# A change to a kernel

A Trainium2 kernel in raw Bass. Each change is traced through the code before it is run; then its result is given, and at the end why.

## The inputs

From the reference program:

~~~python
kernel_name = 'mk_adj_preln_d2_adj_r2_21fa0e'
~~~

The reference program's inputs, by name, type and shape:

~~~text
x: float32 [64, 128, 256]
adj: int32 [64, 128, 128]
L0_gnn_W1: float32 [256, 512]
L0_gnn_att_src1: float32 [4, 128]
L0_gnn_att_dst1: float32 [4, 128]
L0_gnn_b1: float32 [512]
L0_gnn_W2: float32 [512, 256]
L0_gnn_att_src2: float32 [1, 256]
L0_gnn_att_dst2: float32 [1, 256]
L0_gnn_b2: float32 [256]
L1_gnn_weights: float32 [2, 256, 256]
L1_gnn_bias: float32 [16, 256]
~~~

## The kernel

This version passes the check below. Lines that stand in the diff are not repeated here, as marked.

~~~python
import concourse.bass as bass
from concourse import mybir
from contextlib import ExitStack
def gat_graphconv_block(
    nc: bass.Bass,
    x: bass.AP,
    adj: bass.AP,
    W1: bass.AP,
    att_src1: bass.AP,
    att_dst1: bass.AP,
    b1: bass.AP,
    W2: bass.AP,
    att_src2: bass.AP,
    att_dst2: bass.AP,
    b2: bass.AP,
    W3: bass.AP,
    label_bias: bass.AP,
    out: bass.AP,
):
    F32 = mybir.dt.float32
    F32R = mybir.dt.float32r
    BF16 = mybir.dt.bfloat16
    I32 = mybir.dt.int32
    ALU = mybir.AluOpType
    ACT = mybir.ActivationFunctionType
    AX = mybir.AxisListType
    G, N, D = x.shape
    H, FH = att_src1.shape
    HF = H * FH
    KD = D // 128
    KH = HF // 128
    HALF = HF // 2
    C1 = HALF + 4
    C2 = D + 2
    SLOPE = 0.2
    EPS = 1e-5
    NEG = -float(2 ** 32)
# ... lines 38 to 43 stand in the diff
    adj_v = adj.rearrange("g s d -> s g d")
    def row_of(h):
# ... lines 46 to 66 stand in the diff
        def pb(name, shape):
            return ctx.enter_context(nc.psum_tensor(name, shape, F32))
# ... lines 69 to 75 stand in the diff
        n0_all = sb("n0_all", [128, G])
        w1_hi = sb("w1_hi", [128, KD, 2, C1], F32R)
        w1_lo = sb("w1_lo", [128, KD, 2, C1], F32R)
        w2_hi = sb("w2_hi", [128, KH, C2], F32R)
        w2_lo = sb("w2_lo", [128, KH, C2], F32R)
        w3_hi = sb("w3_hi", [128, KD, D], F32R)
        w3_lo = sb("w3_lo", [128, KD, D], F32R)
        b1_bc = sb("b1_bc", [128, HF])
        b2_bc = sb("b2_bc", [128, D])
        ident = sb("ident", [128, 128])
        ident_bf = sb("ident_bf", [128, 128], BF16)
        off_diag = sb("off_diag", [128, 128], BF16)
        sel_src1 = sb("sel_src1", [RW, H, 128], F32R)
        sel_dst1 = sb("sel_dst1", [RW, H, 128], F32R)
        sel_src2 = sb("sel_src2", [RW, 128], F32R)
        sel_dst2 = sb("sel_dst2", [RW, 128], F32R)
        label_rows = sb("label_rows", [RW, D], F32R)
        minus_half = sb("minus_half", [128, 2])
        eps_col = sb("eps_col", [128, 2])
        staged = [G * D]
        def stage(*shape):
            size = 1
            for n in shape:
                size *= n
            staged[0] -= size
            names = "abc"[:len(shape)]
            return x_all[:, staged[0]:staged[0] + size].rearrange(
                f"p ({' '.join(names)}) -> p {' '.join(names)}", **dict(zip(names, shape)))
        w1_f = stage(KD, HF)
        w2_f = stage(KH, D)
        w3_f = stage(2, KD * D).rearrange("p j (k i) -> p j k i", k=KD)
        w1_cat = stage(KD, 2 * C1).rearrange("p k (a n) -> p k a n", a=2)
        w2_cat = stage(KH, C2)
        att1_bc = stage(2, HF)
        att2_bc = stage(2, D)
        w_att = stage(1, HF)[:, 0, :]
        lab = stage(2, D)[0:1]
        lab_f = stage(2, D)[0:1]
        assert staged[0] >= (AHEAD + 2) * 2 * D
        fold = sb("fold", [RW, 8])
        lab_parts = sb("lab_parts", [1, 4, D], F32R)
        hn = two("hn", [128, D])
        hT_hi = two("hT_hi", [128, KD, 128], F32R)
        hT_f = two("hT_f", [128, KD, 128])
        hT_lo = two("hT_lo", [128, KD, 128], F32R)
        xl = two("xl", [128, HF])
        ab1 = two("ab1", [128, CW], F32R)
        rows1 = two("rows1", [RW, 128], F32R)
        L1 = two("L1", [128, H, 128])
        nmax1 = two("nmax1", [128, H])
        sum1 = two("sum1", [128, H])
        rsum1 = two("rsum1", [128, H])
        P1 = two("P1", [128, H, 128])
        PT1 = two("PT1", [128, H, 128])
        elu_e = two("elu_e", [128, HF])
        h1 = two("h1", [128, HF])
        h1_hi = two("h1_hi", [128, KH, 128], F32R)
# ... lines 133 to 139 stand in the diff
        rsum2 = two("rsum2", [128, 1])
        P2 = two("P2", [128, 128])
        PT2 = two("PT2", [128, 128])
        h2n = two("h2n", [128, D])
        h2T_hi = two("h2T_hi", [128, KD, 128], F32R)
        h2T_f = two("h2T_f", [128, KD, 128])
        h2T_lo = two("h2T_lo", [128, KD, 128], F32R)
        bn1 = sb("bn1", [128, 2, 6])
        mv1 = sb("mv1", [128, 2, 2])
        ve1 = sb("ve1", [128, 2])
        rstd1 = sb("rstd1", [128, 2])
        bn2 = sb("bn2", [128, 6])
        mv2 = two("mv2", [128, 2])
        ve2 = sb("ve2", [128, 1])
        rstd2 = sb("rstd2", [128, 1])
# ... lines 155 to 170 stand in the diff
        s_xl1, s_ab1hi, s_ab1, s_xlsb = sem("xl1"), sem("ab1hi"), sem("ab1_done"), sem("xl_sb")
        s_R1, s_rows1, s_z1, s_sc1, s_max1, s_exp1, s_rsum1, s_P1 = (
            sem(n) for n in ("R1", "rows1_sb", "z1", "scaled1", "max1", "exp1", "rsum1_done", "P1_done"))
        s_PT, s_PT1, s_attn1, s_E, s_elu_a, s_h1, s_h1hi, s_h1lo = (
            sem(n) for n in ("PT", "PT1_sb", "attn1", "elu_exp", "elu_a", "h1_done", "h1hi", "h1lo"))
        s_xl2, s_ab2hi, s_n0col, s_ab2, s_xl2sb = sem("xl2"), sem("ab2hi"), sem("n0col"), sem("ab2_done"), sem("xl2_sb")
        s_R2, s_rows2, s_z2, s_sc2, s_max2, s_exp2, s_rsum2, s_P2 = (
            sem(n) for n in ("R2", "rows2_sb", "z2", "scaled2", "max2", "exp2", "rsum2_done", "P2_done"))
        s_P2T, s_PT2, s_attn2, s_x2, s_bn2, s_mv2, s_rs2a, s_rs2, s_h2n = (
            sem(n) for n in ("P2T", "PT2_sb", "attn2", "x2", "bn2_done", "mv2_done", "rs2a", "rs2", "h2n_done"))
        s_T2, s_h2hi, s_h2lo, s_fin, s_out, s_stored = (
            sem(n) for n in ("T2", "h2hi", "h2lo", "final", "out_done", "stored"))
        block = ctx.enter_context(nc.Block())
        def of_graph(tile, g, width, graphs=1):
            return tile[:, bass.ds(g * width, graphs * width)]
# ... lines 186 to 210 stand in the diff
            pool.memset(ident[:, :], 0.0).then_inc(s_ident, 1)
            pool.memset(off_diag[:, :], NEG).then_inc(s_ident, 1)
            pool.memset(minus_half[:, :], -0.5).then_inc(s_ident, 1)
            pool.memset(eps_col[:, :], EPS).then_inc(s_ident, 1)
            pool.wait_ge(s_ident, 4)
            pool.affine_select(out=ident[:, :], in_=ident[:, :], compare_op=ALU.not_equal, fill=1.0,
                               base=0, pattern=[[-1, 128]], channel_multiplier=1).then_inc(s_ident, 1)
# ... lines 218 to 224 stand in the diff
                pool.wait_ge(s_rs1a, g + 2)
                pool.tensor_tensor(rstd1[:, :], ve1[:, :], minus_half[:, :], ALU.pow).then_inc(s_rs1, 2)
            def split_h1(g, p):
                pool.wait_ge(s_h1hi, g + 1)
                pool.tensor_tensor(h1_lo[p][:, :, :].rearrange("p a b -> p (a b)"), h1[p][:, :],
                                   h1_hi[p][:, :, :].rearrange("p a b -> p (a b)").bitcast(F32),
# ... lines 231 to 261 stand in the diff
                pair = of_graph(mask_all, g, N, 2).rearrange("p (g d) -> p g d", g=2)
                pool.tensor_tensor(pair, pair, off_diag[:, :].unsqueeze(1).broadcast_to([128, 2, 128]),
                                   ALU.mult).then_inc(s_mask, 2)
            def add_bias2(g, p):
                pool.wait_ge(s_ident, 6)
# ... lines 267 to 274 stand in the diff
            for j, a in enumerate((att_src1, att_dst1)):
                act.dma_start(att1_bc[:, j, :], a.rearrange("h f -> (h f)").unsqueeze(0).broadcast_to([128, HF])).then_inc(s_w1dma, 16)
            act.dma_start(b1_bc[:, :], b1.unsqueeze(0).broadcast_to([128, HF])).then_inc(s_w1dma, 16)
            act.dma_start(w2_f[:, :, :], W2.rearrange("(k p) n -> p k n", p=128)).then_inc(s_w2dma, 16)
            for j, a in enumerate((att_src2, att_dst2)):
                act.dma_start(att2_bc[:, j, :], a.broadcast_to([128, D])).then_inc(s_w2dma, 16)
            act.dma_start(b2_bc[:, :], b2.unsqueeze(0).broadcast_to([128, D])).then_inc(s_w2dma, 16)
# ... lines 282 to 292 stand in the diff
                act.activation(of_graph(mask_all, g, N), of_graph(adj_all, g, N), ACT.Relu, bias=1.0, scale=-1.0,
# ... lines 294 to 300 stand in the diff
                act.activation(hT_f[p][:, :, :], psum, ACT.Relu)
                act.activation(hT_hi[p][:, :, :], psum, ACT.Relu).then_inc(s_hThi, 1)
            def score_rows1(g, p):
                act.wait_ge(s_R1, g + 1)
# ... lines 305 to 311 stand in the diff
                act.wait_ge(s_max1, g + 1)
                for h in range(H):
                    last = act.activation(L1[p][:, h, :], L1[p][:, h, :], ACT.Exp, bias=nmax1[p][:, h:h + 1],
                                          accum_out=sum1[p][:, h:h + 1])
# ... lines 316 to 351 stand in the diff
                act.activation(h2T_f[p][:, :, :], psum, ACT.Relu)
# ... lines 353 to 369 stand in the diff
            def link(ins):
                prep[0] += 1
                ins.then_inc(s_prep, 1)
                dve.wait_ge(s_prep, prep[0])
            for p in range(2):
# ... lines 375 to 390 stand in the diff
            for h in range(H):
                r = row_of(h)
                dve.tensor_copy(sel_src1[:, h, :], fold[:, r:r + 1].broadcast_to([RW, 128]))
                link(dve.tensor_copy(sel_dst1[:, h, :], fold[:, r + 2:r + 3].broadcast_to([RW, 128])))
            dve.tensor_copy(sel_src2[:, :], fold[:, 0:1].broadcast_to([RW, 128]))
            link(dve.tensor_copy(sel_dst2[:, :], fold[:, 1:2].broadcast_to([RW, 128])))
# ... lines 397 to 403 stand in the diff
                        link(dve.tensor_tensor(w_att[:, 0:D], w2_f[:, k, :], att2_bc[:, j, :], ALU.mult))
                        link(dve.tensor_reduce(w2_cat[:, k, D + j:D + j + 1], w_att[:, 0:D], AX.X, ALU.add))
# ... lines 406 to 411 stand in the diff
                    link(dve.tensor_tensor(w3_f[:, 0, k, k * 128:(k + 1) * 128], w3_f[:, 0, k, k * 128:(k + 1) * 128],
                                           ident[:, :], ALU.add))
                dve.tensor_copy(ident_bf[:, 0:1], ident[:, 0:1]).then_inc(s_w3ready, 1)
                dve.wait_ge(s_labdma, 16)
                link(dve.tensor_tensor(lab_f[:, 0, :], lab[:, 0, :], lab[:, 1, :], ALU.subtract))
                link(dve.tensor_scalar(lab_f[:, 1, :], lab[:, 1, :], float(N), None, ALU.mult))
# ... lines 418 to 429 stand in the diff
                for j in range(2):
# ... lines 431 to 479 stand in the diff
                dve.wait_ge(s_xl2, g + 1)
                dve.tensor_copy(ab2[p][:, 0:2], pY[:, D:C2]).then_inc(s_ab2hi, 1)
                dve.tensor_copy(ab2[p][:, 2:RW:LO], of_graph(n0_all, g, 1).broadcast_to([128, 2])).then_inc(s_n0col, 1)
# ... lines 483 to 543 stand in the diff
                        pe.matmul(pX[:, a, 0:C1], hT_hi[p][:, k, :], w1_hi[:, k, a, :], start=(k == 0), stop=False)
                        pe.matmul(pX[:, a, 0:C1], hT_hi[p][:, k, :], w1_lo[:, k, a, :], start=False, stop=False)
                        mm = pe.matmul(pX[:, a, 0:C1], hT_lo[p][:, k, :], w1_hi[:, k, a, :], start=False, stop=(k == KD - 1))
# ... lines 547 to 560 stand in the diff
                for h in range(H):
                    mm = pe.matmul(pZ[:, h * 128:(h + 1) * 128], sel_src1[:, h, :], rows1[p][:, :], start=False, stop=(h == H - 1))
# ... lines 563 to 589 stand in the diff
                    pe.matmul(pY[:, 0:C2], h1_hi[p][:, k, :], w2_lo[:, k, :], start=False, stop=False)
                    mm = pe.matmul(pY[:, 0:C2], h1_lo[p][:, k, :], w2_hi[:, k, :], start=False, stop=(k == KH - 1))
                mm.then_inc(s_xl2, 1)
# ... lines 593 to 640 stand in the diff
    import numpy as np
    import concourse.bacc as bacc
    from concourse.bass_utils import run_bass_kernel_spmd
    nc = bacc.Bacc("TRN2", target_bir_lowering=False, num_devices=1)
    arrays, args = {}, []
    for name in _INS:
        a = np.ascontiguousarray(inputs[name])
        arrays[f"in_{name}"] = a
        args.append(nc.dram_tensor(f"in_{name}", a.shape, mybir.dt.from_np(a.dtype), kind="ExternalInput").ap())
    args.append(nc.dram_tensor("out", inputs["x"].shape, mybir.dt.float32, kind="ExternalOutput").ap())
    gat_graphconv_block(nc, *args)
    r = run_bass_kernel_spmd(nc, [arrays], core_ids=[0])
    return r.results[0]["out"]
~~~

## The check

Each version is built for the chip and then run in the instruction-level simulator with its race detector on. The run must end, and the outputs must be finite and agree with the reference within bounds. A version can fail by a data race, a semaphore race, a deadlock, NaN or inf, wrong values, a read of memory that it has not written, or a refusal by the build. The simulator fills memory that was never written with NaN and refuses most reads of bytes that still belong to an earlier tile.

## Change 1, to the kernel above

~~~diff
--- before.py
+++ after.py
@@ -38,6 +38,7 @@
     LO = 32
     RW = LO + 8
     CW = 72
+    TURN = 4
     AHEAD = 8
     x_v = x.rearrange("g n c -> n g c")
     out_v = out.rearrange("g n c -> n g c")
@@ -46,21 +47,24 @@
         return 4 * (h // 2) + h % 2
     def pipeline(eng, steps):
         lags = [lag for _, lag in steps]
-        lo = max(lags) + 2 + max(lags) % 2
-        hi = G + min(lags)
-        hi -= (hi - lo) % 2
-        def slot(t, parity):
+        lo = -(-(max(lags) + 2) // TURN) * TURN
+        hi = (G + min(lags)) // TURN * TURN
+        def slot(t, place):
             for stage, lag in steps:
                 g = t - lag
                 if not isinstance(g, int) or 0 <= g < G:
-                    stage(g, (parity + lag) % 2)
+                    stage(g, (place - lag) % TURN)
         for t in range(min(lags), lo):
-            slot(t, t % 2)
-        with eng.Fori(lo // 2, hi // 2) as turn:
-            slot(2 * turn, 0)
-            slot(2 * turn + 1, 1)
+            slot(t, t % TURN)
+        with eng.Fori(lo // TURN, hi // TURN) as turn:
+            for place in range(TURN):
+                slot(TURN * turn + place, place)
         for t in range(hi, G + max(lags)):
-            slot(t, t % 2)
+            slot(t, t % TURN)
+    def after(g, n):
+        return not isinstance(g, int) or g >= n
+    def upto(g, n):
+        return min(g + n, G) if isinstance(g, int) else g + n
     with ExitStack() as ctx:
         def sb(name, shape, dt=F32):
             return ctx.enter_context(nc.sbuf_tensor(name, shape, dt))
@@ -69,7 +73,7 @@
         def sem(name):
             return ctx.enter_context(nc.semaphore(name))
         def two(name, shape, dt=F32):
-            return [sb(f"{name}{p}", shape, dt) for p in range(2)]
+            return 2 * [sb(f"{name}{p}", shape, dt) for p in range(2)]
         x_all = sb("x_all", [128, G * D])
         adj_all = sb("adj_all", [128, G * N], I32)
         mask_all = sb("mask_all", [128, G * N], BF16)
@@ -133,7 +137,7 @@
         h1_lo = two("h1_lo", [128, KH, 128], F32R)
         ab2 = two("ab2", [128, CW], F32R)
         xl2 = two("xl2", [128, D])
-        rows2 = two("rows2", [RW, 128], F32R)
+        rows2 = [sb(f"rows2_{p}", [RW, 128], F32R) for p in range(TURN)]
         L2 = two("L2", [128, 128])
         nmax2 = two("nmax2", [128, 1])
         sum2 = two("sum2", [128, 1])
@@ -155,16 +159,16 @@
         pX = pb("pX", [128, 2, 512])
         pZ = pb("pZ", [128, 512])
         pP = pb("pP", [128, H, 128])
-        pP2 = pP[:, :, :].rearrange("p h s -> p (h s)")
         pA = pb("pA", [128, 512])
         pY = pb("pY", [128, 512])
         pS = pb("pS", [128, 512])
         pT = pb("pT", [128, 512])
         s_L1, s_L2 = sem("leaky1"), sem("leaky2")
-        loads = {k: [sem(f"{k}_dma{q}") for q in range(2)] for k in ("x", "adj")}
+        s_xdma, s_adjdma = sem("x_dma"), sem("adj_dma")
         s_loaded = sem("loaded")
         s_w1dma, s_w2dma, s_w3dma, s_labdma, s_labrow = (sem(n) for n in ("w1dma", "w2dma", "w3dma", "labdma", "labrow"))
-        s_ident, s_consts, s_prep, s_w3T, s_w3ready = (sem(n) for n in ("ident", "consts", "prep", "w3T", "w3ready"))
+        s_ident, s_consts, s_prep, s_w3T, s_w3ready, s_w1ready, s_w2ready = (
+            sem(n) for n in ("ident", "consts", "prep", "w3T", "w3ready", "w1ready", "w2ready"))
         s_bn1, s_mv1, s_rs1a, s_rs1, s_hn = (sem(n) for n in ("bn1_done", "mv1_done", "rs1a", "rs1", "hn_done"))
         s_n0, s_mask, s_xb = sem("n0_done"), sem("mask_done"), sem("x_biased")
         s_T0, s_hThi, s_hTlo = sem("T0"), sem("hThi"), sem("hTlo")
@@ -186,25 +190,22 @@
         @block.sync
         def _(sp):
             def load(g, p):
-                if p:
-                    return
-                q = q_of[0] % 2
-                q_of[0] += 1
+                if p % 2:
+                    return
                 sp.dma_start(of_graph(x_all, g, D, 2).rearrange("n (g c) -> n g c", g=2),
-                             x_v[:, bass.ds(g, 2), :]).then_inc(loads["x"][0], 16)
+                             x_v[:, bass.ds(g, 2), :]).then_inc(s_xdma, 16)
                 sp.dma_start(of_graph(adj_all, g, N, 2).rearrange("n (g c) -> n g c", g=2),
-                             adj_v[:, bass.ds(g, 2), :]).then_inc(loads["adj"][0], 16)
-                sp.wait_ge(loads["x"][0], 8 * g + 16)
-                sp.wait_ge(loads["adj"][0], 8 * g + 16)
+                             adj_v[:, bass.ds(g, 2), :]).then_inc(s_adjdma, 16)
+                sp.wait_ge(s_xdma, 8 * g + 16)
+                sp.wait_ge(s_adjdma, 8 * g + 16)
                 sp.sem_inc(s_loaded, 2)
-            q_of = [0]
             def store(g, p):
-                if not p:
+                if p % 2 == 0:
                     return
                 sp.wait_ge(s_out, g + 1)
                 sp.dma_start(out_v[:, bass.ds(g - 1, 2), :],
                              of_graph(x_all, g - 1, D, 2).rearrange("n (g c) -> n g c", g=2)).then_inc(s_stored, 16)
-            pipeline(sp, [(load, -AHEAD), (store, 6)])
+            pipeline(sp, [(load, -AHEAD), (store, 7)])
             sp.wait_ge(s_stored, 16 * (G // 2))
         @block.gpsimd
         def _(pool):
@@ -218,7 +219,7 @@
             pool.affine_select(out=off_diag[:, :], in_=off_diag[:, :], compare_op=ALU.not_equal, fill=0.0,
                                base=0, pattern=[[-1, 128]], channel_multiplier=1).then_inc(s_ident, 1)
             def inverse_std1(g, p):
-                if p:
+                if p % 2:
                     return
                 pool.wait_ge(s_mv1, g + 2)
                 pool.tensor_tensor(ve1[:, :], mv1[:, :, 1], eps_col[:, :], ALU.add).then_inc(s_rs1a, 2)
@@ -231,31 +232,31 @@
                                    ALU.subtract).then_inc(s_h1lo, 1)
             def inverse_std2(g, p):
                 pool.wait_ge(s_mv2, g + 1)
-                if not isinstance(g, int) or g >= 1:
+                if after(g, 1):
                     pool.wait_ge(s_h2n, g)
                 pool.tensor_tensor(ve2[:, :], mv2[p][:, 1:2], eps_col[:, 0:1], ALU.add).then_inc(s_rs2a, 1)
                 pool.wait_ge(s_rs2a, g + 1)
                 pool.tensor_tensor(rstd2[:, :], ve2[:, :], minus_half[:, 0:1], ALU.pow).then_inc(s_rs2, 1)
             def normalise1(g, p):
                 pool.wait_ge(s_rsum1, g + 1)
-                if not isinstance(g, int) or g >= 2:
+                if after(g, 2):
                     pool.wait_ge(s_PT, g - 1)
                 pool.tensor_tensor(P1[p][:, :, :], L1[p][:, :, :],
                                    rsum1[p][:, :].unsqueeze(2).broadcast_to([128, H, 128]), ALU.mult).then_inc(s_P1, 1)
             def low_h(g, p):
                 pool.wait_ge(s_hThi, g + 1)
-                if not isinstance(g, int) or g >= 2:
+                if after(g, 2):
                     pool.wait_ge(s_xl1, g - 1)
                 pool.tensor_tensor(hT_lo[p][:, :, :], hT_f[p][:, :, :], hT_hi[p][:, :, :].bitcast(F32),
                                    ALU.subtract).then_inc(s_hTlo, 1)
             def low_h2(g, p):
                 pool.wait_ge(s_h2hi, g + 1)
-                if not isinstance(g, int) or g >= 2:
+                if after(g, 2):
                     pool.wait_ge(s_fin, g - 1)
                 pool.tensor_tensor(h2T_lo[p][:, :, :], h2T_f[p][:, :, :], h2T_hi[p][:, :, :].bitcast(F32),
                                    ALU.subtract).then_inc(s_h2lo, 1)
             def mask_off_diagonal(g, p):
-                if p:
+                if p % 2:
                     return
                 pool.wait_ge(s_ident, 6)
                 pool.wait_ge(s_n0, g + 2)
@@ -267,8 +268,8 @@
                 pool.wait_ge(s_hn, g + 1)
                 pool.tensor_tensor(of_graph(x_all, g, D), of_graph(x_all, g, D), b2_bc[:, :], ALU.add).then_inc(s_xb, 1)
             pool.wait_ge(s_w2dma, 64)
-            pipeline(pool, [(low_h2, 5), (normalise1, 1), (split_h1, 2), (inverse_std2, 4), (mask_off_diagonal, -3),
-                            (add_bias2, -1), (low_h, -1), (inverse_std1, -3)])
+            pipeline(pool, [(normalise1, 1), (split_h1, 2), (low_h2, 5), (inverse_std2, 4), (low_h, -1),
+                            (add_bias2, -1), (mask_off_diagonal, -3), (inverse_std1, -3)])
         @block.scalar
         def _(act):
             act.dma_start(w1_f[:, :, :], W1.rearrange("(k p) n -> p k n", p=128)).then_inc(s_w1dma, 16)
@@ -282,11 +283,14 @@
             for j in range(2):
                 act.dma_start(w3_f[:, j, :, :], W3[j].rearrange("(k o) i -> o k i", o=128)).then_inc(s_w3dma, 16)
             act.dma_start(lab[:, :, :], label_bias[0:2, :].unsqueeze(0)).then_inc(s_labdma, 16)
-            act.wait_ge(s_consts, 1)
-            act.wait_ge(s_w3ready, 2)
-            for j in range(2):
-                act.dma_start(label_rows[LO * j + 2:LO * j + 4, :].bitcast(F32),
-                              lab_parts[:, 2 * j:2 * j + 2, :].bitcast(F32)).then_inc(s_labrow, 16)
+            def place_label_rows(g, p):
+                if not isinstance(g, int) or g:
+                    return
+                act.wait_ge(s_consts, 1)
+                act.wait_ge(s_w3ready, 2)
+                for j in range(2):
+                    act.dma_start(label_rows[LO * j + 2:LO * j + 4, :].bitcast(F32),
+                                  lab_parts[:, 2 * j:2 * j + 2, :].bitcast(F32)).then_inc(s_labrow, 16)
             def no_edges(g, p):
                 act.wait_ge(s_labdma, 16)
                 act.wait_ge(s_loaded, g + 1)
@@ -294,7 +298,7 @@
                                accum_out=of_graph(n0_all, g, 1)).then_inc(s_n0, 1)
             def relu_h(g, p):
                 act.wait_ge(s_T0, g + 1)
-                if not isinstance(g, int) or g >= 2:
+                if after(g, 2):
                     act.wait_ge(s_hTlo, g - 1)
                     act.wait_ge(s_xl1, g - 1)
                 psum = pS[:, 0:D].rearrange("p (k n) -> p k n", k=KD)
@@ -305,7 +309,7 @@
                 act.activation(rows1[p][:, :], pT[0:RW, 128:256], ACT.Copy).then_inc(s_rows1, 1)
             def scaled1(g, p):
                 act.wait_ge(s_z1, g + 1)
-                if not isinstance(g, int) or g >= 2:
+                if after(g, 2):
                     act.wait_ge(s_P1, g - 1)
                 act.activation(L1[p][:, :, :].rearrange("p h s -> p (h s)"), pZ[:, :], ACT.Copy, scale=SLOPE).then_inc(s_sc1, 1)
             def exp1(g, p):
@@ -316,36 +320,36 @@
                 last.then_inc(s_exp1, 1)
             def copy_PT1(g, p):
                 act.wait_ge(s_PT, g + 1)
-                if not isinstance(g, int) or g >= 2:
+                if after(g, 2):
                     act.wait_ge(s_attn1, g - 1)
                 act.activation(PT1[p][:, :, :], pP[:, :, :], ACT.Copy).then_inc(s_PT1, 1)
             def elu_exp(g, p):
                 act.wait_ge(s_attn1, g + 1)
-                if not isinstance(g, int) or g >= 2:
+                if after(g, 2):
                     act.wait_ge(s_h1, g - 1)
                 act.activation(elu_e[p][:, :], pA[:, :], ACT.Exp).then_inc(s_E, 1)
             def score_rows2(g, p):
                 act.wait_ge(s_R2, g + 1)
-                if not isinstance(g, int) or g >= 2:
-                    act.wait_ge(s_fin, g - 1)
-                act.activation(rows2[p][:, :], pS[0:RW, 256:384], ACT.Copy).then_inc(s_rows2, 1)
+                if after(g, 4):
+                    act.wait_ge(s_fin, g - 3)
+                act.activation(rows2[p][:, :], pT[0:RW, 256:384], ACT.Copy).then_inc(s_rows2, 1)
             def scaled2(g, p):
                 act.wait_ge(s_z2, g + 1)
-                if not isinstance(g, int) or g >= 2:
+                if after(g, 2):
                     act.wait_ge(s_P2, g - 1)
-                act.activation(L2[p][:, :], pT[:, 256:384], ACT.Copy, scale=SLOPE).then_inc(s_sc2, 1)
+                act.activation(L2[p][:, :], pT[:, 384:512], ACT.Copy, scale=SLOPE).then_inc(s_sc2, 1)
             def exp2(g, p):
                 act.wait_ge(s_max2, g + 1)
                 act.activation(L2[p][:, :], L2[p][:, :], ACT.Exp, bias=nmax2[p][:, :],
                                accum_out=sum2[p][:, :]).then_inc(s_exp2, 1)
             def copy_PT2(g, p):
                 act.wait_ge(s_P2T, g + 1)
-                if not isinstance(g, int) or g >= 2:
+                if after(g, 2):
                     act.wait_ge(s_attn2, g - 1)
-                act.activation(PT2[p][:, :], pT[:, 0:128], ACT.Copy).then_inc(s_PT2, 1)
+                act.activation(PT2[p][:, :], pS[:, 256:384], ACT.Copy).then_inc(s_PT2, 1)
             def relu_h2(g, p):
                 act.wait_ge(s_T2, g + 1)
-                if not isinstance(g, int) or g >= 2:
+                if after(g, 2):
                     act.wait_ge(s_h2lo, g - 1)
                     act.wait_ge(s_fin, g - 1)
                 psum = pS[:, 0:D].rearrange("p (k n) -> p k n", k=KD)
@@ -353,17 +357,17 @@
                 act.activation(h2T_hi[p][:, :, :], psum, ACT.Relu).then_inc(s_h2hi, 1)
             def high_h1(g, p):
                 act.wait_ge(s_h1, g + 1)
-                if not isinstance(g, int) or g >= 2:
+                if after(g, 2):
                     act.wait_ge(s_xl2, g - 1)
                 act.activation(h1_hi[p][:, :, :].rearrange("p a b -> p (a b)"), h1[p][:, :], ACT.Copy).then_inc(s_h1hi, 1)
             def features2(g, p):
                 act.wait_ge(s_ab2, g + 1)
-                if not isinstance(g, int) or g >= 2:
+                if after(g, 2):
                     act.wait_ge(s_attn2, g - 1)
                 act.activation(xl2[p][:, :], pY[:, 0:D], ACT.Copy).then_inc(s_xl2sb, 1)
-            pipeline(act, [(features2, 3), (relu_h2, 5), (high_h1, 2), (copy_PT2, 4), (score_rows1, 0), (no_edges, -4),
-                           (score_rows2, 3), (scaled1, 0), (copy_PT1, 1), (scaled2, 3), (relu_h, -1), (elu_exp, 1),
-                           (exp1, 0), (exp2, 3)])
+            pipeline(act, [(features2, 3), (relu_h2, 5), (high_h1, 2), (place_label_rows, 4), (score_rows1, 0),
+                           (copy_PT2, 4), (copy_PT1, 1), (score_rows2, 3), (no_edges, -4), (scaled1, 0), (scaled2, 3),
+                           (relu_h, -1), (elu_exp, 1), (exp1, 0), (exp2, 3)])
         @block.vector
         def _(dve):
             prep = [0]
@@ -375,16 +379,6 @@
                 dve.memset(ab1[p][:, :].bitcast(F32), 0.0)
                 dve.memset(ab2[p][:, :].bitcast(F32), 0.0)
             dve.memset(label_rows[:, :].bitcast(F32), 0.0).then_inc(s_consts, 1)
-            dve.wait_ge(s_w1dma, 64)
-            for k in range(KD):
-                for j in range(2):
-                    link(dve.tensor_tensor(w_att[:, :], w1_f[:, k, :], att1_bc[:, j, :], ALU.mult))
-                    link(dve.tensor_reduce(w1_cat[:, k, :, HALF + 2 * j:HALF + 2 * j + 2],
-                                           w_att[:, :].rearrange("p (a h f) -> p a h f", a=2, h=2), AX.X, ALU.add))
-            for k in range(KD):
-                link(dve.tensor_copy(w1_cat[:, k, :, 0:HALF], w1_f[:, k, :].rearrange("p (a n) -> p a n", a=2)))
-                link(dve.tensor_copy(w1_hi[:, k, :, :], w1_cat[:, k, :, :]))
-                link(dve.tensor_tensor(w1_lo[:, k, :, :], w1_cat[:, k, :, :], w1_hi[:, k, :, :].bitcast(F32), ALU.subtract))
             dve.wait_ge(s_ident, 6)
             link(dve.tensor_copy(ident_bf[:, :], ident[:, :]))
             link(dve.tensor_tensor(fold[:, :], ident[0:RW, 0:8], ident[0:RW, LO:LO + 8], ALU.add))
@@ -397,7 +391,23 @@
             for p in range(2):
                 link(dve.memset(ab2[p][:, 3:RW:LO].bitcast(F32), 1.0))
             dve.tensor_copy(ident_bf[:, 0:1], ident[:, 0:1]).then_inc(s_consts, 1)
-            def late_weights():
+            def prepare_w1(g, p):
+                if not isinstance(g, int) or g:
+                    return
+                dve.wait_ge(s_w1dma, 64)
+                for k in range(KD):
+                    for j in range(2):
+                        link(dve.tensor_tensor(w_att[:, :], w1_f[:, k, :], att1_bc[:, j, :], ALU.mult))
+                        link(dve.tensor_reduce(w1_cat[:, k, :, HALF + 2 * j:HALF + 2 * j + 2],
+                                               w_att[:, :].rearrange("p (a h f) -> p a h f", a=2, h=2), AX.X, ALU.add))
+                for k in range(KD):
+                    link(dve.tensor_copy(w1_cat[:, k, :, 0:HALF], w1_f[:, k, :].rearrange("p (a n) -> p a n", a=2)))
+                    link(dve.tensor_copy(w1_hi[:, k, :, :], w1_cat[:, k, :, :]))
+                    link(dve.tensor_tensor(w1_lo[:, k, :, :], w1_cat[:, k, :, :], w1_hi[:, k, :, :].bitcast(F32), ALU.subtract))
+                dve.tensor_copy(ident_bf[:, 0:1], ident[:, 0:1]).then_inc(s_w1ready, 1)
+            def prepare_w2(g, p):
+                if not isinstance(g, int) or g:
+                    return
                 dve.wait_ge(s_w2dma, 64)
                 for k in range(KH):
                     for j in range(2):
@@ -406,6 +416,10 @@
                 link(dve.tensor_copy(w2_cat[:, :, 0:D], w2_f[:, :, :]))
                 link(dve.tensor_copy(w2_hi[:, :, :], w2_cat[:, :, :]))
                 link(dve.tensor_tensor(w2_lo[:, :, :], w2_cat[:, :, :], w2_hi[:, :, :].bitcast(F32), ALU.subtract))
+                dve.tensor_copy(ident_bf[:, 0:1], ident[:, 0:1]).then_inc(s_w2ready, 1)
+            def prepare_w3(g, p):
+                if not isinstance(g, int) or g:
+                    return
                 dve.wait_ge(s_w3dma, 32)
                 link(dve.tensor_tensor(w3_f[:, 0, :, :], w3_f[:, 0, :, :], w3_f[:, 1, :, :], ALU.add))
                 for k in range(KD):
@@ -418,12 +432,15 @@
                 link(dve.tensor_copy(lab_parts[:, 0:2, :], lab_f[:, :, :]))
                 dve.tensor_tensor(lab_parts[:, 2:4, :], lab_f[:, :, :], lab_parts[:, 0:2, :].bitcast(F32),
                                   ALU.subtract).then_inc(s_w3ready, 1)
+            def split_w3(g, p):
+                if not isinstance(g, int) or g:
+                    return
                 dve.wait_ge(s_w3T, 1)
                 w3T = pZ[:, :].rearrange("p (k o) -> p k o", k=KD)
                 link(dve.tensor_copy(w3_hi[:, :, :], w3T))
                 dve.tensor_tensor(w3_lo[:, :, :], w3T, w3_hi[:, :, :].bitcast(F32), ALU.subtract).then_inc(s_w3ready, 1)
             def stats1(g, p):
-                if p:
+                if p % 2:
                     return
                 dve.wait_ge(s_ident, 6)
                 dve.wait_ge(s_loaded, g + 2)
@@ -431,49 +448,51 @@
                     dve.bn_stats(bn1[:, j, :], of_graph(x_all, g + j, D)).then_inc(s_bn1, 1)
                 dve.wait_ge(s_ident, 6)
                 dve.wait_ge(s_bn1, g + 2)
-                if not isinstance(g, int) or g >= 2:
+                if after(g, 2):
                     dve.wait_ge(s_hn, g)
                 dve.bn_aggr(mv1[:, 0, :], bn1[:, 0, :])
                 dve.bn_aggr(mv1[:, 1, :], bn1[:, 1, :]).then_inc(s_mv1, 2)
             def layer_norm1(g, p):
                 dve.wait_ge(s_rs1, g + 1)
-                if not isinstance(g, int) or g >= 2:
+                if after(g, 2):
                     dve.wait_ge(s_T0, g - 1)
-                dve.tensor_scalar(hn[p][:, :], of_graph(x_all, g, D), mv1[:, p, 0:1], rstd1[:, p:p + 1],
+                dve.tensor_scalar(hn[p][:, :], of_graph(x_all, g, D), mv1[:, p % 2, 0:1], rstd1[:, p % 2:p % 2 + 1],
                                   ALU.subtract, ALU.mult).then_inc(s_hn, 1)
             def layer_norm2(g, p):
                 dve.wait_ge(s_rs2, g + 1)
-                if not isinstance(g, int) or g >= 2:
+                if after(g, 2):
                     dve.wait_ge(s_T2, g - 1)
                 dve.tensor_scalar(h2n[p][:, :], of_graph(x_all, g, D), mv2[p][:, 0:1], rstd2[:, :],
                                   ALU.subtract, ALU.mult).then_inc(s_h2n, 1)
-            def scores1(g, p):
+            def high_scores1(g, p):
                 dve.wait_ge(s_xl1, g + 1)
-                cols = pX[:, :, HALF:C1]
-                hi = ab1[p][:, 0:8].rearrange("p (a c) -> p a c", a=2)
-                dve.tensor_copy(hi, cols).then_inc(s_ab1hi, 1)
+                dve.tensor_copy(ab1[p][:, 0:8].rearrange("p (a c) -> p a c", a=2), pX[:, :, HALF:C1]).then_inc(s_ab1hi, 1)
+            def low_scores1(g, p):
                 dve.wait_ge(s_ab1hi, g + 1)
-                dve.tensor_tensor(ab1[p][:, LO:LO + 8].rearrange("p (a c) -> p a c", a=2), cols, hi.bitcast(F32),
+                dve.tensor_tensor(ab1[p][:, LO:LO + 8].rearrange("p (a c) -> p a c", a=2), pX[:, :, HALF:C1],
+                                  ab1[p][:, 0:8].rearrange("p (a c) -> p a c", a=2).bitcast(F32),
                                   ALU.subtract).then_inc(s_ab1, 1)
             def features1(g, p):
-                if not isinstance(g, int) or g >= 2:
+                if after(g, 2):
                     dve.wait_ge(s_attn1, g - 1)
                 dve.tensor_tensor(xl[p][:, :].rearrange("p (a n) -> p a n", a=2), pX[:, :, 0:HALF],
                                   b1_bc[:, :].rearrange("p (a n) -> p a n", a=2), ALU.add).then_inc(s_xlsb, 1)
-            def max1(g, p):
+            def leaky1(g, p):
                 dve.wait_ge(s_sc1, g + 1)
                 dve.tensor_tensor(L1[p][:, :, :].rearrange("p h s -> p (h s)"), pZ[:, :],
                                   L1[p][:, :, :].rearrange("p h s -> p (h s)"), ALU.max).then_inc(s_L1, 1)
+            def max1(g, p):
                 dve.wait_ge(s_L1, g + 1)
                 dve.tensor_reduce(nmax1[p][:, :], L1[p][:, :, :], AX.X, ALU.max, negate=True).then_inc(s_max1, 1)
             def recip1(g, p):
                 dve.wait_ge(s_exp1, g + 1)
                 dve.reciprocal(rsum1[p][:, :], sum1[p][:, :]).then_inc(s_rsum1, 1)
-            def elu(g, p):
+            def elu_clamp(g, p):
                 dve.wait_ge(s_E, g + 1)
                 dve.tensor_scalar(elu_e[p][:, :], elu_e[p][:, :], 1.0, -1.0, ALU.min, ALU.add).then_inc(s_elu_a, 1)
+            def elu_max(g, p):
                 dve.wait_ge(s_elu_a, g + 1)
-                if not isinstance(g, int) or g >= 2:
+                if after(g, 2):
                     dve.wait_ge(s_h1lo, g - 1)
                 dve.tensor_tensor(h1[p][:, :], pA[:, :], elu_e[p][:, :], ALU.max).then_inc(s_h1, 1)
             def scores2(g, p):
@@ -483,61 +502,70 @@
                 dve.wait_ge(s_ab2hi, g + 1)
                 dve.tensor_tensor(ab2[p][:, LO:LO + 2], pY[:, D:C2], ab2[p][:, 0:2].bitcast(F32),
                                   ALU.subtract).then_inc(s_ab2, 1)
+            def leaky2(g, p):
+                dve.wait_ge(s_sc2, g + 1)
+                dve.tensor_tensor(L2[p][:, :], pT[:, 384:512], L2[p][:, :], ALU.max).then_inc(s_L2, 1)
             def max2(g, p):
-                dve.wait_ge(s_sc2, g + 1)
-                dve.tensor_tensor(L2[p][:, :], pT[:, 256:384], L2[p][:, :], ALU.max).then_inc(s_L2, 1)
                 dve.wait_ge(s_L2, g + 1)
                 dve.tensor_reduce(nmax2[p][:, :], L2[p][:, :], AX.X, ALU.max, negate=True).then_inc(s_max2, 1)
-            def normalise2(g, p):
+            def recip2(g, p):
                 dve.wait_ge(s_exp2, g + 1)
                 dve.reciprocal(rsum2[p][:, :], sum2[p][:, :]).then_inc(s_rsum2, 1)
+            def normalise2(g, p):
                 dve.wait_ge(s_rsum2, g + 1)
-                if not isinstance(g, int) or g >= 2:
+                if after(g, 2):
                     dve.wait_ge(s_P2T, g - 1)
                 dve.tensor_scalar(P2[p][:, :], L2[p][:, :], rsum2[p][:, :], None, ALU.mult).then_inc(s_P2, 1)
             def residual1(g, p):
                 dve.wait_ge(s_attn2, g + 1)
                 dve.wait_ge(s_xb, g + 1)
                 dve.tensor_tensor(of_graph(x_all, g, D), pY[:, 0:D], of_graph(x_all, g, D), ALU.add).then_inc(s_x2, 1)
+            def stats2(g, p):
                 dve.wait_ge(s_ident, 6)
                 dve.wait_ge(s_x2, g + 1)
                 dve.bn_stats(bn2[:, :], of_graph(x_all, g, D)).then_inc(s_bn2, 1)
+            def aggregate2(g, p):
                 dve.wait_ge(s_ident, 6)
                 dve.wait_ge(s_bn2, g + 1)
-                if not isinstance(g, int) or g >= 2:
+                if after(g, 2):
                     dve.wait_ge(s_h2n, g - 1)
                 dve.bn_aggr(mv2[p][:, :], bn2[:, :]).then_inc(s_mv2, 1)
             def residual2(g, p):
                 dve.wait_ge(s_fin, g + 1)
                 dve.wait_ge(s_h2n, g + 1)
-                dve.tensor_tensor(of_graph(x_all, g, D), pP2[:, 0:D], of_graph(x_all, g, D), ALU.add).then_inc(s_out, 1)
-            late_weights()
-            pipeline(dve, [(elu, 2), (recip1, 1), (normalise2, 4), (scores1, 0), (features1, 0), (residual2, 5),
-                           (residual1, 4), (layer_norm1, -2), (max1, 0), (layer_norm2, 4), (max2, 3), (stats1, -3),
+                dve.tensor_tensor(of_graph(x_all, g, D), pZ[:, 0:D], of_graph(x_all, g, D), ALU.add).then_inc(s_out, 1)
+            pipeline(dve, [(elu_clamp, 2), (recip1, 1), (recip2, 4), (elu_max, 2), (normalise2, 4), (prepare_w1, 0),
+                           (high_scores1, 0), (low_scores1, 0), (features1, 0), (residual2, 6), (split_w3, 4),
+                           (residual1, 4), (layer_norm1, -2), (stats2, 4), (leaky1, 0), (aggregate2, 4), (max1, 0),
+                           (layer_norm2, 4), (leaky2, 3), (stats1, -3), (max2, 3), (prepare_w2, 0), (prepare_w3, 3),
                            (scores2, 2)])
         @block.tensor
         def _(pe):
-            pe.wait_ge(s_w3ready, 1)
-            for ki in range(KD):
-                for ko in range(KD):
-                    mm = pe.transpose(pZ[:, ki * D + ko * 128:ki * D + (ko + 1) * 128],
-                                      w3_f[:, 0, ko, ki * 128:(ki + 1) * 128], ident[:, :])
-            mm.then_inc(s_w3T, 1)
             pe.wait_ge(s_consts, 2)
-            pe.wait_ge(s_w3ready, 3)
-            pe.wait_ge(s_labrow, 32)
+            def transpose_w3(g, p):
+                if not isinstance(g, int) or g:
+                    return
+                pe.wait_ge(s_w3ready, 1)
+                pe.wait_ge(s_L1, 4)
+                for ki in range(KD):
+                    for ko in range(KD):
+                        mm = pe.transpose(pZ[:, ki * D + ko * 128:ki * D + (ko + 1) * 128],
+                                          w3_f[:, 0, ko, ki * 128:(ki + 1) * 128], ident[:, :])
+                mm.then_inc(s_w3T, 1)
             def transpose_h(g, p):
                 pe.wait_ge(s_hn, g + 1)
-                if not isinstance(g, int) or g >= 4:
-                    pe.wait_ge(s_rows2, g - 3)
-                if not isinstance(g, int) or g >= 1:
+                if after(g, 5):
+                    pe.wait_ge(s_PT2, g - 4)
+                if after(g, 1):
                     pe.wait_ge(s_hThi, g)
                 for k in range(KD):
                     mm = pe.transpose(pS[:, k * 128:(k + 1) * 128], hn[p][:, k * 128:(k + 1) * 128], ident[:, :])
                 mm.then_inc(s_T0, 1)
             def project1(g, p):
+                if isinstance(g, int) and g == 0:
+                    pe.wait_ge(s_w1ready, 1)
                 pe.wait_ge(s_hTlo, g + 1)
-                if not isinstance(g, int) or g >= 1:
+                if after(g, 1):
                     pe.wait_ge(s_xlsb, g)
                 for a in range(2):
                     for k in range(KD):
@@ -547,14 +575,18 @@
                 mm.then_inc(s_xl1, 1)
             def transpose_scores1(g, p):
                 pe.wait_ge(s_ab1, g + 1)
-                if not isinstance(g, int) or g >= 4:
-                    pe.wait_ge(s_PT2, g - 3)
+                if after(g, 4):
+                    pe.wait_ge(s_L2, g - 3)
                 pe.transpose(pT[0:CW, 128:256], ab1[p][:, :].bitcast(F32), ident[:, :]).then_inc(s_R1, 1)
             def scores1(g, p):
                 pe.wait_ge(s_mask, g + 1)
                 pe.wait_ge(s_rows1, g + 1)
-                if not isinstance(g, int) or g >= 1:
+                if after(g, 1):
                     pe.wait_ge(s_L1, g)
+                if isinstance(g, int) and g == 4:
+                    pe.wait_ge(s_w3ready, 3)
+                if after(g, 6):
+                    pe.wait_ge(s_out, g - 5)
                 pe.matmul(pZ[:, :].rearrange("p (h s) -> p h s", h=H), of_graph(mask_all, g, N),
                           ident_bf[:, :].unsqueeze(1).broadcast_to([128, H, 128]), start=True, stop=False)
                 pe.matmul(pZ[:, :], rows1[p][:, :], sel_dst1[:, :, :].rearrange("p h s -> p (h s)"), start=False, stop=False)
@@ -563,27 +595,27 @@
                 mm.then_inc(s_z1, 1)
             def transpose_P1(g, p):
                 pe.wait_ge(s_P1, g + 1)
-                if not isinstance(g, int) or g >= 1:
+                if after(g, 1):
                     pe.wait_ge(s_PT1, g)
-                if not isinstance(g, int) or g >= 4:
-                    pe.wait_ge(s_out, g - 3)
                 for h in range(H):
                     mm = pe.transpose(pP[:, h, :], P1[p][:, h, :], ident[:, :])
                 mm.then_inc(s_PT, 1)
             def attend1(g, p):
                 pe.wait_ge(s_PT1, g + 1)
                 pe.wait_ge(s_xlsb, g + 1)
-                if not isinstance(g, int) or g >= 1:
+                if after(g, 1):
                     pe.wait_ge(s_h1, g)
                 for h in range(H):
                     mm = pe.matmul(pA[:, h * 128:(h + 1) * 128], xl[p][:, h * FH:(h + 1) * FH], PT1[p][:, h, :],
                                    start=True, stop=True)
                 mm.then_inc(s_attn1, 1)
             def project2(g, p):
+                if isinstance(g, int) and g == 0:
+                    pe.wait_ge(s_w2ready, 1)
                 pe.wait_ge(s_h1lo, g + 1)
-                if not isinstance(g, int) or g >= 1:
+                if after(g, 1):
                     pe.wait_ge(s_xl2sb, g)
-                if not isinstance(g, int) or g >= 2:
+                if after(g, 2):
                     pe.wait_ge(s_x2, g - 1)
                 for k in range(KH):
                     pe.matmul(pY[:, 0:C2], h1_hi[p][:, k, :], w2_hi[:, k, :], start=(k == 0), stop=False)
@@ -593,48 +625,45 @@
             def transpose_scores2(g, p):
                 pe.wait_ge(s_ab2, g + 1)
                 pe.wait_ge(s_n0col, g + 1)
-                if not isinstance(g, int) or g >= 2:
-                    pe.wait_ge(s_h2hi, g - 1)
-                pe.wait_ge(s_hThi, min(g + 4, G) if isinstance(g, int) else g + 4)
-                pe.transpose(pS[0:CW, 256:384], ab2[p][:, :].bitcast(F32), ident[:, :]).then_inc(s_R2, 1)
+                pe.wait_ge(s_rows1, upto(g, 4))
+                pe.transpose(pT[0:CW, 256:384], ab2[p][:, :].bitcast(F32), ident[:, :]).then_inc(s_R2, 1)
             def scores2(g, p):
                 pe.wait_ge(s_rows2, g + 1)
-                if isinstance(g, int):
-                    pe.wait_ge(s_rows1, min(g + 4, G))
-                else:
-                    pe.wait_ge(s_rows1, g + 4)
-                pe.matmul(pT[:, 256:384], of_graph(mask_all, g, N), ident_bf[:, :], start=True, stop=False)
-                pe.matmul(pT[:, 256:384], rows2[p][:, :], sel_dst2[:, :], start=False, stop=False)
-                pe.matmul(pT[:, 256:384], sel_src2[:, :], rows2[p][:, :], start=False, stop=True).then_inc(s_z2, 1)
+                z2 = pT[:, 384:512]
+                pe.matmul(z2, of_graph(mask_all, g, N), ident_bf[:, :], start=True, stop=False)
+                pe.matmul(z2, rows2[p][:, :], sel_dst2[:, :], start=False, stop=False)
+                pe.matmul(z2, sel_src2[:, :], rows2[p][:, :], start=False, stop=True).then_inc(s_z2, 1)
             def transpose_P2(g, p):
                 pe.wait_ge(s_P2, g + 1)
-                if isinstance(g, int):
-                    pe.wait_ge(s_L2, min(g + 1, G))
-                else:
-                    pe.wait_ge(s_L2, g + 1)
-                pe.transpose(pT[:, 0:128], P2[p][:, :], ident[:, :]).then_inc(s_P2T, 1)
+                if after(g, 1):
+                    pe.wait_ge(s_h2hi, g)
+                pe.transpose(pS[:, 256:384], P2[p][:, :], ident[:, :]).then_inc(s_P2T, 1)
             def attend2(g, p):
                 pe.wait_ge(s_PT2, g + 1)
-                pe.wait_ge(s_xl2sb, min(g + 2, G) if isinstance(g, int) else g + 2)
+                pe.wait_ge(s_xl2sb, upto(g, 2))
                 pe.matmul(pY[:, 0:D], PT2[p][:, :], xl2[p][:, :], start=True, stop=True).then_inc(s_attn2, 1)
             def transpose_h2(g, p):
                 pe.wait_ge(s_h2n, g + 1)
-                pe.wait_ge(s_hThi, min(g + 6, G) if isinstance(g, int) else g + 6)
-                pe.wait_ge(s_rows2, min(g + 2, G) if isinstance(g, int) else g + 2)
+                pe.wait_ge(s_hThi, upto(g, 6))
                 for k in range(KD):
                     mm = pe.transpose(pS[:, k * 128:(k + 1) * 128], h2n[p][:, k * 128:(k + 1) * 128], ident[:, :])
                 mm.then_inc(s_T2, 1)
             def convolve(g, p):
                 pe.wait_ge(s_h2lo, g + 1)
-                pe.wait_ge(s_PT1, min(g + 4, G) if isinstance(g, int) else g + 4)
+                pe.wait_ge(s_L1, upto(g, 6))
+                if after(g, 1):
+                    pe.wait_ge(s_out, g)
+                if isinstance(g, int) and g == 0:
+                    pe.wait_ge(s_w3ready, 3)
+                    pe.wait_ge(s_labrow, 32)
                 for k in range(KD):
-                    pe.matmul(pP2[:, 0:D], h2T_hi[p][:, k, :], w3_hi[:, k, :], start=(k == 0), stop=False)
-                    pe.matmul(pP2[:, 0:D], h2T_hi[p][:, k, :], w3_lo[:, k, :], start=False, stop=False)
-                    pe.matmul(pP2[:, 0:D], h2T_lo[p][:, k, :], w3_hi[:, k, :], start=False, stop=False)
-                pe.matmul(pP2[:, 0:D], rows2[p][:, :], label_rows[:, :], start=False, stop=True).then_inc(s_fin, 1)
-            pipeline(pe, [(project1, 0), (transpose_P2, 4), (transpose_scores1, 0), (convolve, 5), (transpose_scores2, 3),
-                          (attend2, 4), (scores1, 0), (transpose_P1, 1), (scores2, 3), (transpose_h, -1), (attend1, 1),
-                          (project2, 2), (transpose_h2, 4)])
+                    pe.matmul(pZ[:, 0:D], h2T_hi[p][:, k, :], w3_hi[:, k, :], start=(k == 0), stop=False)
+                    pe.matmul(pZ[:, 0:D], h2T_hi[p][:, k, :], w3_lo[:, k, :], start=False, stop=False)
+                    pe.matmul(pZ[:, 0:D], h2T_lo[p][:, k, :], w3_hi[:, k, :], start=False, stop=False)
+                pe.matmul(pZ[:, 0:D], rows2[p][:, :], label_rows[:, :], start=False, stop=True).then_inc(s_fin, 1)
+            pipeline(pe, [(project1, 0), (convolve, 6), (transpose_w3, 4), (transpose_scores1, 0), (transpose_P2, 4),
+                          (transpose_P1, 1), (transpose_scores2, 3), (attend2, 4), (scores1, 0), (scores2, 3),
+                          (transpose_h, -1), (attend1, 1), (project2, 2), (transpose_h2, 4)])
 _INS = ["x", "adj", "L0_gnn_W1", "L0_gnn_att_src1", "L0_gnn_att_dst1", "L0_gnn_b1", "L0_gnn_W2", "L0_gnn_att_src2",
         "L0_gnn_att_dst2", "L0_gnn_b2", "L1_gnn_weights", "L1_gnn_bias"]
 def kernel(**inputs):
~~~

### Trace

1. The diff, in order.
- Constants: `TURN = 4`; `pipeline` unrolls four slots per loop turn and passes `(place - lag) % TURN`; helpers `after` and `upto` are added.
- `two` returns two tiles listed twice; `rows2` gets four tiles; `pP2` goes.
- The four load semaphores become `s_xdma` and `s_adjdma`; `s_w1ready` and `s_w2ready` are new.
- SP: store lag goes from 6 to 7.
- Pool: order only.
- ACT: label DMAs become stage `place_label_rows` at lag 4. `rows2` is read from pT[256:384], z2 from pT[384:512], PT2 from pS[256:384].
- DVE: weight preparation becomes stages w1 (0), w2 (0), w3 (3), split (4). Several stages are split; `residual2` reads pZ at lag 6.
- PE: `transpose_w3` at lag 4, `convolve` at lag 6 into pZ, with new waits.

2. Loop bounds. DVE and PE have maximum lag 6, so lo = ceil(8/4)*4 = 8. ACT and Pool have 5, so lo = 8. SP has 7, so lo = 12. Each lo is a multiple of 4, so graph t-lag has remainder (place-lag)%4. Does a symbolic graph ever skip an initial condition? `scores1` starts the loop at g=8 against `after(g,6)`, and `transpose_h` at g=9 against 5. The one-time stages occur at t=0, 3 and 4, and `convolve` 0 at t=6, all in the prologue. For `upto` without min, hi is at most G-1 on PE. `convolve` g+6 is then t and `transpose_h2` g+6 is t+2; with t at most hi-1, neither exceeds G. All are reachable.

3. Buffer parity. `two` tiles at p and p+2 are the same, so p%2 selects as before. `mv1` and `rstd1` use `p % 2`. `rows2[p]` is read by `convolve` at slot g+6. `score_rows2(g)` runs at slot g+3 and waits `s_fin >= g-3`, hence graph g-4 is finished: exactly the tile being reused. That fin comes at slot g+2, so it is also available.

4. Space. `rows2` adds 2*128*4 = 1024 bytes per partition. The staged assert with D=256, H=4, FH=128 (consistent with the bank shapes) suggests G near 64. Then x, adj and mask take 64*1792 = 114688 bytes and the rest about 92500 plus under 1500 of small tiles. With 1024 more the sum is near 209700, below about 208 KiB. This is an estimate. Semaphore count: minus 2, plus 2.

5. SP and the staged weights. The first store (g=1) is at t=8, after load(16), so graphs 0 to 17 load before any `s_out` wait. The assert keeps staging beyond graph 19. Load 18 at t=10 follows `s_out >= 2`, and load 20 follows `s_out >= 4`. `s_out` 1 needs fin 1, which needs `s_w3ready` 3 and `s_labrow` 32, and DVE has then passed every preparation. The staged reads are complete. `s_xdma` waits 16, 32, ... for g=0, 2, ..., each awaited before the next issue, so no mixed increments.

6. Does the dummy `dve.tensor_copy(ident_bf[:, 0:1], ...)` race with PE reads of `ident_bf`? The w1 copy precedes `s_w1ready`, which PE awaits before any score. The w2 copy is in slot 0 after `leaky1(0)`, which awaited sc1 and hence z1(0); `scores1(1)` needs rows1(1), which comes from ab1(1), later on the DVE FIFO. The w3 copy is in slot 3 after `leaky1(3)` and `leaky2(0)`, so both score matmuls of slot 3 have ended; `scores1(4)` needs ab1(4), later. Closed.

7. pZ at slot 4. `transpose_w3` waits `s_L1 >= 4`, graph 3 consumed. DVE `split_w3` needs w3T; before it DVE needs only xl1(4), already issued. PE `scores1(4)` waits `s_w3ready >= 3`. Three increments exist: identity added, lab_parts, split. ACT's label DMA waits for 2, raised in DVE slot 3. No cycle.

8. pZ in slot t. `convolve(t-6)` waits `s_L1 >= t` and `s_out >= t-6`, so graph t-1's leaky and graph t-7's residual are done. `scores1(t)` waits `s_out >= t-5`, graph t-6. DVE reaches `residual2(t-6)` after high, low and features of t, which need only `project1(t)`, earlier on PE. At t=6 this is fin 1, then out 1, then scores1(6). ACT `scaled1` reads only afterwards. The bank is exclusive.

9. pT. `transpose_scores1(t)` waits `s_L2 >= t-3`, so leaky2(t-4) is done, and scaled2 and rows2 with it. `transpose_scores2(t-3)` waits rows1(t). `scores2(t-3)` waits rows2(t-3). In the tail `transpose_scores1` is absent; `transpose_scores2(t-3)` waits ab2, issued on DVE after `leaky2(t-4)` and after max2 has awaited `s_L2`. Closed.

10. pS. `transpose_P2(t-4)` waits `s_h2hi >= t-4`, i.e. relu_h2(t-5), which ACT issues after relu_h(t). For g=0, relu_h(4) is covered by project1(4) waiting hTlo(4). `transpose_h(t+1)` waits PT2 of graph t-4 (`g - 4` with g = t+1). `transpose_h2(t-4)` waits hThi up to graph t+1, and `attend2` awaited PT2(t-4). ACT does relu_h2, rows1, PT2 and relu_h in that order, each after its PE producer.

11. pY. `attend2(t-4)` waits xl2sb(t-3), whose `features2` awaited ab2. `project2(t-2)` waits x2 of t-4. For the last attend2, residual1(G-2) precedes normalise2(G-1) on DVE, and P2 is awaited.

12. Circular waits in one slot. Chain: recip1(t-1), normalise1, transpose_P1, copy_PT1. Chain: ab1(t), R1, rows1(t), R2(t-3), rows2, scores2. Chain: attn2(t-4), residual1, stats2, then leaky1(t), then aggregate2, inverse_std2, h2n, T2. leaky1 needs z1(t), which PE issues before `transpose_h2`. inverse_std2 needs only low_h2(t-5) ahead of it, which needs h2hi, early on ACT. `relu_h` needs T0(t+1), before `transpose_h2`. max2(t-3) follows layer_norm2, and exp2 is last on ACT. PE's wait for P2(t-4) uses exp2 from slot t-1. No cycle appears.

13. Operands. PSUM stays with PE, ACT and DVE; Pool touches SBUF only, as the Trainium skill's PSUM page demands. Each output fits one 2 KiB bank, and fp32 transposes do not accumulate.

14. Forecast. The riskiest new access is convolve's sharing of pZ with the first-layer scores; `s_L1` with `upto(g, 6)` and `s_out` with `g - 5` close it. The remaining doubt is the SBUF estimate and a slot-order cycle missed. A pass is expected.

Verdict before the run: it passes the check (chance of passing: 88 in 100).

### Result

The version passed the check.

## Why change 1 passed

A near version failed with a data race:

~~~text
PsumBankConflict: PSUM bank conflict (core 0): DVE READ(pZ) and the earlier PE WRITE(pZ) both use PSUM bank 2, partitions 0-31, and nothing orders them: the earlier instruction is PE instruction #3587 and engine DVE is only synchronized with PE instructions through #3581.
Prior Instruction I-4037 :  PE Matmult out=[dt.float32@pZ_set:[[512, 128], [1, 256]]] in=[dt.float32r@w3_hi_set+256:[[512, 128], [1, 256]], dt.float32r@h2T_lo1_set+128:[[256, 128], [1, 128]]] start_tensor_calc=False stop_tensor_calc=False tile_size=(128, 128) tile_position=(0, 0) 
[cut]
~~~

From that version to this one:

~~~diff
--- before.py
+++ after.py
@@ -652,4 +652,6 @@
                 pe.wait_ge(s_h2lo, g + 1)
                 pe.wait_ge(s_L1, upto(g, 6))
+                if after(g, 1):
+                    pe.wait_ge(s_out, g)
                 if isinstance(g, int) and g == 0:
                     pe.wait_ge(s_w3ready, 3)
~~~

The riskiest place is bank pZ, which now holds both the first-layer scores and `convolve`'s result. `convolve(g)` runs at slot g+6 and overwrites what `residual2(g-1)` reads through `pZ[:, 0:D]`.

While first-layer scores still run, `scores1(g+5)`, one slot earlier on PE, already does `pe.wait_ge(s_out, g - 5)`, which for that graph is `s_out >= g`. In the tail, once g+5 reaches G, no `scores1` is left. `pe.wait_ge(s_L1, upto(g, 6))` is then capped at G and says nothing about `residual2`. Up to graph G-2, `transpose_h2(g+1)`, also one slot earlier on PE, still helps: it waits for `s_h2n` of a `layer_norm2(g+1)` that DVE issues after `residual2(g-1)`. For the last graph, G-1, that stage has ended too, and only `convolve`'s own `if after(g, 1): pe.wait_ge(s_out, g)` orders PE behind that read.

The near version lacks exactly this wait. Its message pairs a DVE READ(pZ) with a PE Matmult from `h2T_lo1` and `w3_hi`, `convolve`'s third product at k=1 for an odd graph. DVE is synchronized only through #3581. The write, #3587, is six later, and that product is the sixth matmul of a `convolve`. If waits take no number, #3581 is the previous `convolve`'s last matmul. That fits the final pair, graphs G-2 and G-1 (likely), whose slots hold no other PE work.

The rule is the message's: accesses by two engines to one PSUM bank and quadrant must be ordered. The Trainium skill's PSUM page says the same.

The trace in hindsight. Step 8 decided it: it counts `convolve`'s `s_out >= t-6` as graph t-7's residual. It never separates the tail, in whose last slot this wait stands alone, and step 14 credits "`s_out` with `g - 5`", which is absent there. Its "need only `project1(t)`" is also too narrow: `features1(t)` waits for attn1(t-2) as well, which comes from an earlier slot.

Step 7, "DVE needs only xl1(4)": slot 4 also awaits E(2), elu_a(2), exp1(3), exp2(0), rsum2(0) and attn1(2), among others, before `split_w3`.

Step 12, "needs only low_h2(t-5) ahead of it": `normalise1` and `split_h1` also precede `inverse_std2` on Pool.

Step 13, "fp32 transposes do not accumulate": the PSUM page says this only of 1- and 2-byte transposes.

Step 4 guessed G. The pass settles the open space and slot-cycle doubts for the build and simulator; the chip is not run.

To carry over. When a software pipeline moves a stage's output into a PSUM bank shared with another stage, check the tail slots, where the other stage and its waits have ended, for a wait that still orders each overwrite behind the last read.
